# A change to a kernel

A Trainium2 kernel in raw Bass. Each change is traced through the code before it is run; then its result is given, and at the end why.

## The inputs

From the reference program:

~~~python
kernel_name = 'mk_vit_tower_d4_tok_img1024_r4_225faa'
~~~

The reference program's inputs, by name, type and shape:

~~~text
x: float32 [32, 3, 96, 96]
L0_tok_weight: float32 [256, 768]
L0_tok_class_token: float32 [1, 1, 256]
L0_tok_pos_embedding: float32 [1, 1, 256]
L0_attn_Wq: float32 [256, 256]
L0_attn_Wk: float32 [256, 256]
L0_attn_Wv: float32 [256, 256]
L0_attn_u: float32 [16, 16]
L0_attn_v: float32 [16, 16]
L0_attn_Wo: float32 [256, 256]
L0_attn_bo: float32 [256]
L0_ffn_w1: float32 [1024, 256]
L0_ffn_conv_w: float32 [1024, 1, 3]
L0_ffn_conv_b: float32 [1024]
L0_ffn_w2: float32 [256, 1024]
L1_attn_W1: float32 [256, 256]
L1_attn_b1: float32 [256]
L1_attn_W2: float32 [16, 256]
L1_attn_b2: float32 [16]
L1_attn_W3: float32 [16, 256]
L1_attn_b3: float32 [16]
L1_attn_A: float32 [256, 16]
L1_ffn_W1: float32 [4, 256, 1024]
L1_ffn_b1: float32 [4, 1024]
L1_ffn_W2: float32 [4, 1024, 256]
L1_ffn_b2: float32 [4, 256]
L1_ffn_Wu: float32 [256, 1]
L1_ffn_bu: float32 [1]
L2_attn_W_in: float32 [256, 1024]
L2_attn_conv_w: float32 [4, 1, 512]
L2_attn_conv_b: float32 [512]
L2_attn_W_x: float32 [512, 96]
L2_attn_W_dt: float32 [64, 512]
L2_attn_b_dt: float32 [512]
L2_attn_A_log: float32 [512, 16]
L2_attn_D: float32 [512]
L2_attn_W_out: float32 [512, 256]
L2_ffn_router_w: float32 [256, 16]
L2_ffn_gate_w: float32 [16, 256, 256]
L2_ffn_up_w: float32 [16, 256, 256]
L2_ffn_down_w: float32 [16, 256, 256]
L3_attn_w_ln1: float32 [256]
L3_attn_w_ln2: float32 [256]
L3_attn_W_qkvz: float32 [256, 3072]
L3_attn_W_ba: float32 [256, 16]
L3_attn_conv_w: float32 [2048, 4]
L3_attn_dt_bias: float32 [8]
L3_attn_A_log: float32 [8]
L3_attn_gate_norm_w: float32 [128]
L3_attn_W_out: float32 [1024, 256]
L3_attn_W_router: float32 [256, 8]
L3_attn_W_gate_e: float32 [8, 256, 128]
L3_attn_W_up_e: float32 [8, 256, 128]
L3_attn_W_down_e: float32 [8, 128, 256]
L3_ffn_w_ln1: float32 [256]
L3_ffn_Wq: float32 [256, 1024]
L3_ffn_Wkva: float32 [256, 64]
L3_ffn_Wkvb: float32 [32, 512]
L3_ffn_Wo: float32 [1024, 256]
L3_ffn_w_ln2: float32 [256]
L3_ffn_Wgate: float32 [256, 8]
L3_ffn_expert_bias: float32 [8]
L3_ffn_Wg: float32 [8, 256, 128]
L3_ffn_Wu: float32 [8, 256, 128]
L3_ffn_Wd: float32 [8, 128, 256]
L3_ffn_sWg: float32 [1, 256, 128]
L3_ffn_sWu: float32 [1, 256, 128]
L3_ffn_sWd: float32 [1, 128, 256]
~~~

## The kernel

This version passes the check below. Parts that the changes do not touch are left out, as marked.

~~~python
import math
from contextlib import ExitStack
import concourse.bass as bass
import numpy as np
from concourse import mybir
ALU = mybir.AluOpType
ACT = mybir.ActivationFunctionType
F32 = mybir.dt.float32
F32R = mybir.dt.float32r
BF16 = mybir.dt.bfloat16
U32 = mybir.dt.uint32
X = mybir.AxisListType.X
P = 128
B, S, D = 32, 37, 256
G = 3
TT = G * S
NT = 11
# ... lines 18 to 39 left out
    def sb(name, shape, dt=F32):
        return stack.enter_context(nc.sbuf_tensor(name, shape, dt))
# ... lines 42 to 44 left out
def chain(eng, sem, at=0):
    n = [0]
    def link(ins):
        n[0] += 1
        ins.then_inc(sem, 1)
        eng.wait_ge(sem, at + n[0] + 1)
    link.count = lambda: n[0]
# ... lines 52 to 56 left out
def norm_transpose(nc, name, h, xT, ident, eps, center, w_dram=None, w_plus=0.0, x_tok=None, turn=True,
                   loads=(), ahead=(), arms=()):
    with ExitStack() as stack:
        sb, ps = bufs(nc, stack)
# ... lines 61 to 68 left out
        half = sb(f"{name}_half", [TT, NT])
# ... lines 70 to 76 left out
        block = stack.enter_context(nc.Block())
# ... lines 78 to 129 left out
        def _(pool):
            for made in arms:
                arm(nc, made)
            for n, (a, b) in enumerate(halves):
                pool.wait_ge(s["var_ready"], n + 2)
                nc.gpsimd.tensor_tensor(rstd[:, a:b], var[:, a:b], half[:, a:b], ALU.pow).then_inc(s["rstd_ready"], 1)
# ... lines 136 to 172 left out
        sb, ps = bufs(nc, stack)
# ... lines 174 to 179 left out
        wq = sb("tok_wq", [P, NK, D], BF16)
# ... lines 181 to 186 left out
        add = sb("tok_addend", [TT, NT, D])
        pos = sb("tok_pos", [TT, D])
        ss = sb("tok_ssb", [TT, NT])
        ms = sb("tok_msb", [TT, NT])
        mx = sb("tok_mx", [TT, NT])
        half = sb("tok_halfb", [TT, NT])
        r = sb("tok_rb", [TT, NT])
        sc = sb("tok_sc", [TT, NT])
# ... lines 195 to 201 left out
        block = stack.enter_context(nc.Block())
        @block.sync
        def _(sp):
            sp.dma_start(w[:, :, :], d["tok_w"]).then_inc(s["tok_w_in"], 16)
            for g, (a, b) in enumerate(parts):
                for lo, hi in ROWS:
                    sp.dma_start(x[lo:hi, a:b, :], d["patches"][lo:hi, a:b, :]).then_inc(s[f"tok_x{g}"], 16)
            for lo, hi in ROWS:
                sp.dma_start(add[lo:hi, :, :], d["tok_addend"][lo:hi]).then_inc(s["tok_add_in"], 16)
                sp.dma_start(pos[lo:hi, :], d["tok_pos"][lo:hi]).then_inc(s["tok_add_in"], 16)
# ... lines 212 to 249 left out
            def turn(i):
                pe.wait_ge(s["tok_q_ready"], i + 2)
                if i >= 2:
                    pe.wait_ge(s["tok_qT"], i)
                for k in range(NK):
                    last = nc.tensor.transpose(pt[i % 2][:, k * P:k * P + TT], qb[:, i, k * P:(k + 1) * P],
                                               identb[0:TT, 0:TT])
                last.then_inc(s["tok_turned"], 1)
# ... lines 258 to 312 left out
            def add(i):
                dve.wait_ge(s["tok_mm"], i + 2)
                dve.wait_ge(s["tok_base"], i + 2)
                nc.vector.scalar_tensor_tensor(h[:, i, :], po[i % 2][0:TT, 0:D], inv[:, i:i + 1], h[:, i, :], ALU.mult,
                                               ALU.add).then_inc(s["tok_hdone"], 1)
# ... lines 318 to 341 left out
        sb, ps = bufs(nc, stack)
# ... lines 343 to 350 left out
        kx = sb("a_kx", [P, NP, 2, NT, S])
# ... lines 352 to 410 left out
            def _(pool):
                norm_pool(nc, pool, n, small)
                nc.gpsimd.memset(ones[:, :], 1.0).then_inc(n["ones"], 1)
                pool.wait_ge(n["x_dve"], NT - len(ACT_TILES))
                nc.gpsimd.memset(qm[:, :, :, :], 0.0).then_inc(n["zero_q"], 1)
                nc.gpsimd.memset(kx[:, :, :, :, :], 0.0).then_inc(n["zero_k"], 1)
                nc.gpsimd.memset(r0[:, :, T:T + 1], 0.0)
                nc.gpsimd.memset(vt[:, :, :, :, :, :], 0.0).then_inc(n["zero_v"], 1)
# ... lines 419 to 467 left out
            def seqs(x):
                return x.rearrange("p (t s j) -> p t s j", s=G, j=S)
# ... lines 470 to 523 left out
                def by_seq(x):
                    return x.rearrange("p (b j) -> p b j", j=S)
# ... lines 526 to 539 left out
                    nc.vector.tensor_tensor(at, at, tmp, ALU.add).then_inc(n["rot"], 1)
# ... lines 541 to 577 left out
                def turn(u):
                    pe.wait_ge(s["norm"], u + 1)
                    if u >= 2:
                        pe.wait_ge(s["pT"], u - 1)
                    for j in range(4):
                        last = nc.tensor.transpose(psT[0:PR, u % 2, j * TT:(j + 1) * TT],
                                                   flat2(e[:, u % 3, 2 * j:2 * j + 2, :]), ident[0:TT, 0:TT])
                    last.then_inc(s["turned"], 1)
# ... lines 586 to 631 left out
                def weights(u):
                    act.wait_ge(s["turned"], u + 1)
                    if u >= 2:
                        act.wait_ge(s["mix"], u - 1)
                    nc.scalar.activation(pT[:, u % 2, :, :].rearrange("p j t -> p (j t)"), psT[0:PR, u % 2, 0:4 * TT],
                                         ACT.Copy).then_inc(s["pT"], 1)
                def mixed(u):
                    act.wait_ge(s["mix"], u + 1)
                    if u >= 2:
                        act.wait_ge(s["out"], u - 1)
                    nc.scalar.activation(oT[:, u % 2, :], psM[:, 0:TT], ACT.Copy).then_inc(s["oT"], 1)
# ... lines 643 to 665 left out
                    nc.vector.tensor_tensor(four(mm), four(mm), part[0], ALU.add).then_inc(s["sc"], 1)
# ... lines 667 to 669 left out
                def normed(u):
                    dve.wait_ge(s["exp"], u + 1)
                    ee, total = e[:, u % 3, :, :], sm[:, u % 3, :]
                    link(nc.vector.tensor_reduce(total[:, HS:HG], ee[:, HS:HG, :], X, ALU.add))
                    link(nc.vector.reciprocal(total, total))
                    nc.vector.tensor_tensor(ee, ee, total.unsqueeze(2).broadcast_to([TT, HG, S]), ALU.mult
                                            ).then_inc(s["norm"], 1)
                def add(t):
                    dve.wait_ge(s["out"], 2 * t + 2)
                    nc.vector.tensor_tensor(h[:, t, :], h[:, t, :], psO[0:TT, 0:D], ALU.add).then_inc(s["h"], 1)
# ... lines 680 to 714 left out
        sb, ps = bufs(nc, stack)
# ... lines 716 to 731 left out
        mx = sb("f_mx", [TT, NT])
        sc = sb("f_sc", [TT, NT])
# ... lines 734 to 744 left out
        pm = ps("f_pm", [P, NCH, BANK])
# ... lines 746 to 751 left out
        block = stack.enter_context(nc.Block())
# ... lines 753 to 834 left out
        def _(pool):
            for u in range(2):
                nc.gpsimd.memset(hp[u][:, :, :], 0.0).then_inc(s["f_edge"], 1)
            for g, (a, b) in enumerate(groups):
                pool.wait_ge(s["f_bc2"], g + 2)
                nc.gpsimd.tensor_tensor(act1[:, 0:MP, a * TT:b * TT], act1[:, 0:MP, a * TT:b * TT],
                                        bc[:, a * TT:b * TT].unsqueeze(1).broadcast_to([P, MP, (b - a) * TT]), ALU.mult
                                        ).then_inc(s["f_scaled"], 1)
# ... lines 843 to 926 left out
            def add(g):
                for n in range(*groups[g]):
                    dve.wait_ge(s["f_out_mm"], n + 2)
                    nc.vector.scalar_tensor_tensor(h[:, n, :], pm[0:TT, n % NCH, 0:D], inv[:, n:n + 1], h[:, n, :],
                                                   ALU.mult, ALU.add).then_inc(s["f_hdone"], 1)
# ... lines 932 to 952 left out
    bias = sb(f"{name}_bias", [TT, n])
# ... lines 954 to 958 left out
        sb, ps = bufs(nc, stack)
# ... lines 960 to 967 left out
        (w, bias, _), loads = linear(sb, "gp", d["g_w"], W, d["g_bias"])
# ... lines 969 to 972 left out
        block = stack.enter_context(nc.Block())
# ... lines 974 to 979 left out
        def _(sp):
            for dst, src in loads:
                sp.dma_start(dst, src).then_inc(s["w_in"], 16)
            for dst, src, landed in ahead:
                sp.dma_start(dst, src).then_inc(landed, 16)
        @block.gpsimd
        def _(pool):
            norm_pool(nc, pool, s, small)
            for g, (a, b) in enumerate(GROUPS[:-1]):
                for t in range(a, b):
                    pool.wait_ge(s["out"], t + 1)
                    nc.gpsimd.tensor_tensor(h[:, t, :], h[:, t, :], ln[:, t, :], ALU.add)
# ... lines 992 to 1064 left out
def norm_dve(nc, dve, s, link, h, xn, small, eps, center, w=None, w_plus=0.0, scale=1.0):
    stats, mv, var, half, rstd, shift = small
# ... lines 1067 to 1100 left out
    stats, mv, var, half, rstd, shift = small
# ... lines 1102 to 1105 left out
    stats, mv, var, half, rstd, shift = small
# ... lines 1107 to 1134 left out
def normed_experts(nc, name, h, acc, xT, ident, eps, center, w_norm, w_plus, w_dram, E, U, FC, gated, layer, extra,
                   loads, up_bias=None, w0=None, w0_in=None):
    I = FC * P
# ... lines 1138 to 1146 left out
    L = E // U - 1
# ... lines 1148 to 1151 left out
    with ExitStack() as stack:
        sb, ps = bufs(nc, stack)
# ... lines 1154 to 1177 left out
        mx = sb(f"{name}_mx", [TT, NT])
# ... lines 1179 to 1193 left out
        block = stack.enter_context(nc.Block())
# ... lines 1195 to 1254 left out
        def _(pe):
# ... lines 1256 to 1267 left out
            def up(i, u, g, first=False):
                lo, hi = GROUPS[g]
                N = (hi - lo) * TT
# ... lines 1271 to 1338 left out
        def _(act):
            norm_act(nc, act, n, h, xn, small, center)
            act.wait_ge(n["armed"], 1)
            def weights(i, u):
                r, q = raw(i, u)
                act.wait_ge(s[f"w{r}"], (q + (r > 0)) * 16 + 1)
                if L:
                    act.wait_ge(s[f"used{u}"], i + 1)
                nc.scalar.activation(wh[u][:, :], w[r][:, :], ACT.Copy).then_inc(s[f"wh{r}"], 1)
            def main(i, u, m):
                g, f = divmod(m, FC)
                lo, hi = GROUPS[g]
                N = (hi - lo) * TT
# ... lines 1352 to 1413 left out
        def _(dve):
# ... lines 1415 to 1515 left out
            def unit(i, u, g, before):
                lo, hi = GROUPS[g]
                N = (hi - lo) * TT
# ... lines 1519 to 1565 left out
def turned_experts(nc, d, h, xT, ident, w0, w0_in):
    E, FC = 4, 8
    I = FC * P
# ... lines 1569 to 1572 left out
    TV = B * S
# ... lines 1574 to 1576 left out
    with ExitStack() as stack:
        sb, ps = bufs(nc, stack)
# ... lines 1579 to 1599 left out
        block = stack.enter_context(nc.Block())
# ... lines 1601 to 1610 left out
        def _(sp):
            sp.dma_start(wu[:, :, :], d["e_wu"]).then_inc(n["c_in"], 16)
            sp.dma_start(b1[:, :], d["e_b1"]).then_inc(n["c_in"], 16)
            sp.dma_start(rank[:, :, :, :], d["e_rank"]).then_inc(n["c_in"], 16)
            for e in range(1, E):
                sp.wait_ge(n["wl"], 4 * e)
                sp.dma_start(w0[:, :], d["e_w"][e]).then_inc(n["w_in"], 16)
        @block.gpsimd
        def _(pool):
            norm_pool(nc, pool, n, small)
            for e in range(E):
                for q in range(4):
                    at = slice(q * Q, (q + 1) * Q)
                    pool.wait_ge(n["wh"], 4 * e + q + 1)
                    nc.gpsimd.tensor_tensor(wl[e % 2][:, at], w0[:, at], wh[e % 2][:, at].bitcast(F32), ALU.subtract
                                            ).then_inc(n["wl"], 1)
# ... lines 1627 to 1700 left out
        def _(act):
# ... lines 1702 to 1719 left out
            def main(m):
                e, g = units[m // FC]
                N = COLS[g][1] - COLS[g][0]
# ... lines 1723 to 1727 left out
            def high(m):
                N = hid(m).stop - hid(m).start
# ... lines 1730 to 1746 left out
        def _(dve):
# ... lines 1748 to 1766 left out
            def by_seq(x, lo, hi):
                return x[:, lo:hi].rearrange("p (s j) -> p s j", j=S)
# ... lines 1769 to 1791 left out
            def low(m):
                N = hid(m).stop - hid(m).start
# ... lines 1794 to 1824 left out
        sb, ps = bufs(nc, stack)
# ... lines 1826 to 1842 left out
def stage_scan(nc, d, h, xT, ident):
    DI, R, N, K = 512, 64, 16, 4
    C = DI // P
    SP = S + K - 1
    NB = (B + 1) // NCH
    W = C * CH
    with ExitStack() as stack:
        sb, ps = bufs(nc, stack)
# ... lines 1851 to 1856 left out
        with ExitStack() as inner:
# ... lines 1858 to 1878 left out
            def _(sp):
                sp.wait_ge(s["s_dbl"], NCH + 1)
                for t in range(NCH):
                    for m in range(2):
                        sp.dma_start(bc_dram[t, :, m, :], xdbl[R + m * N:R + (m + 1) * N, t * CH:(t + 1) * CH]
                                     ).then_inc(s["s_bc_out"], 16)
                sp.wait_ge(s["s_bc_out"], 6 * 16 + 1)
# ... lines 1886 to 1911 left out
            def _(act):
                nc.scalar.activation(a[:, :, :], a[:, :, :], ACT.Exp).then_inc(s["s_a_exp"], 1)
                def first_tap(c):
# ... lines 1915 to 1917 left out
                    nc.scalar.activation(acc[c % 2][:, :, :], xp[c % 2][:, :, 0:S], ACT.Identity, scale=cw[:, c, 0:1],
                                         bias=cb[:, c:c + 1]).then_inc(s["s_tap0"], 1)
# ... lines 1920 to 1944 left out
            def _(pool):
                for n in range(2):
                    nc.gpsimd.memset(xp[n][:, :, :], 0.0).then_inc(s["s_edge"], 1)
                for t in range(NCH):
                    pool.wait_ge(s["s_u"], t + 2)
                    lf, ef = (flat2(x[:, t, :, :]) for x in (ln, e))
                    nc.gpsimd.tensor_tensor(lf, lf, ef, ALU.subtract).then_inc(s["s_log"], 1)
# ... lines 1952 to 2004 left out
        with ExitStack() as inner:
            sb2, ps2 = bufs(nc, inner)
            HC, YB, DB = 2, 6, 4
            HW = HC * CH
# ... lines 2009 to 2022 left out
            zero = sb2("c_zerob", [P, HW // S])
# ... lines 2024 to 2030 left out
            def slot(t, n):
                bank, half = divmod(n - done[t], 2)
                return po[0:TT, bank, half * D:(half + 1) * D]
            def wide(ap):
# ... lines 2035 to 2056 left out
            def _(act):
                act.wait_ge(s["c_zero"], 2)
                for k, (u, n) in enumerate(at):
# ... lines 2060 to 2062 left out
                    for c in range(HC):
                        last = nc.scalar.activation(da[k % 2][:, c * CH:(c + 1) * CH], delta[:, t, c0 + c, :], ACT.Exp,
                                                    scale=a[:, n, c0 + c:c0 + c + 1])
# ... lines 2066 to 2095 left out
            def _(pe):
                def project(t, n):
# ... lines 2098 to 2128 left out
                def add(n):
                    t = max(x for x in range(NCH) if done[x] <= n)
                    dve.wait_ge(s["c_out_mm"], min(n + 2 - (n - done[t]) % 2, done[t + 1]) + 1)
                    nc.vector.tensor_tensor(h[:, n, :], h[:, n, :], slot(t, n), ALU.add).then_inc(s["c_out"], 1)
# ... lines 2133 to 2191 left out
def capacity_experts(nc, d, x, xT, layer, tables, w, w_in, w_dram, h, ident):
    E, F, J = 16, 2, 3
    I = F * P
# ... lines 2195 to 2198 left out
    w_r, bias_r, _ = layer
    iota, base, sel, ranks, token = tables
    with ExitStack() as stack:
        sb, ps = bufs(nc, stack)
# ... lines 2203 to 2209 left out
        mx = sb("mt_mx", [TT, NT])
# ... lines 2211 to 2218 left out
        one = sb("mt_one", [2 * E, T])
# ... lines 2220 to 2222 left out
        rows = sb("mt_rowsb", [P, J, E], U32)
# ... lines 2224 to 2240 left out
        turned = [pu[0][:, 0, :], pu[0][:, 1, :], pu[1][:, 0, :]]
        block = stack.enter_context(nc.Block())
# ... lines 2243 to 2245 left out
        def _(sp):
            def weights(e):
                if e >= RB:
                    sp.wait_ge(s["me_split"], e - RB + 2)
                sp.dma_start(w[e % RB][:, :], w_dram[e]).then_inc(w_in[e % RB], 16)
# ... lines 2251 to 2328 left out
        def _(pe):
# ... lines 2330 to 2356 left out
            def turn(e):
# ... lines 2358 to 2410 left out
        def _(dve):
            link = chain(dve, s["mt_v"])
            wide = [TT, NT, E]
# ... lines 2414 to 2523 left out
        sb, _ = bufs(nc, stack)
# ... lines 2525 to 2552 left out
def stage_delta(nc, d, h, xT, ident):
    HK, HV, DK, K = 4, 8, 128, 4
    CV = 2 * HK + HV
# ... lines 2556 to 2559 left out
    with ExitStack() as stack:
        sb, ps = bufs(nc, stack)
        mix = sb("d_mix", [P, CV, T])
# ... lines 2563 to 2565 left out
        half = sb("d_half", [TT, HV])
# ... lines 2567 to 2576 left out
        with ExitStack() as inner:
# ... lines 2578 to 2608 left out
            def _(sp):
                for c in range(2, CV):
                    sp.wait_ge(s["dc_lo"], c)
                    sp.dma_start(w[c % 2][:, :], d["d_w_qkv"][ORDER[c]]).then_inc(s[f"dc_w{c % 2}"], 16)
            @block.tensor
            def _(pe):
                def project(c):
# ... lines 2616 to 2767 left out
        with ExitStack() as inner:
            sb2, ps2 = bufs(nc, inner)
            s = late
            pT = sb2("d_pT", [TT, NT, HV, TT])
# ... lines 2772 to 2779 left out
            W = HV * TT
# ... lines 2781 to 2797 left out
            wide = [TT, HV, TT]
            deep = [TT, HV, DK]
            split = [x[0:B].rearrange("b h i j -> (b h) (i j)").rearrange("(g p) n -> g p n", g=2)
                     for x in (a_dram, t_dram)]
            def heads(p):
# ... lines 2803 to 2914 left out
            def _(pe):
# ... lines 2916 to 2979 left out
                def project(i):
# ... lines 2981 to 3018 left out
            def _(act):
# ... lines 3020 to 3041 left out
                def squares(i):
                    act.wait_ge(s["do_o_mm"], i + 2)
                    act.wait_ge(s["do_ms"], i + 1)
                    nc.scalar.activation(sq, heads(po), ACT.Square).then_inc(s["do_sq"], 1)
# ... lines 3046 to 3051 left out
                for n in range(NCH):
                    act.wait_ge(s["da_bt_mm"], n + 2)
                    lo, hi = GROUPS[n]
                    src = pd[1][0:2 * HV, n, 0:(hi - lo) * TT] if n < 2 else pk[1][0:2 * HV, 0, 0:(hi - lo) * TT]
                    nc.scalar.activation(bT[:, lo * TT:hi * TT], src, ACT.Copy).then_inc(s["da_bt"], 1)
                for i in range(NT):
# ... lines 3058 to 3060 left out
                    nc.scalar.activation(ex[i % 2].rearrange("p (o h) x -> p o (h x)", o=2),
                                         pd[i % 2][0:TT, :, 0:W2], ACT.Exp).then_inc(s["da_exp"], 1)
# ... lines 3063 to 3068 left out
                nc.scalar.activation(wo, wo, ACT.Copy, scale=gw[:, 0:1]).then_inc(s["do_wo"], 1)
# ... lines 3070 to 3078 left out
            def _(dve):
# ... lines 3080 to 3087 left out
                def products(i):
                    dve.wait_ge(s["da_mask"], i + 2)
                    dve.wait_ge(s["da_kk_mm"], i + 2)
                    if i >= AM:
                        dve.wait_ge(s[f"da_out{i % AM}"], i // AM * G * 2 * 16 + 1)
# ... lines 3093 to 3131 left out
                def gate(i):
# ... lines 3133 to 3136 left out
                    nc.vector.tensor_tensor(core, zs[n % ZR], heads(po), ALU.mult).then_inc(s["do_g"], 1)
# ... lines 3138 to 3146 left out
                def norm(i):
# ... lines 3148 to 3151 left out
                def add(i):
                    dve.wait_ge(s["do_out_mm"], i + 2)
                    nc.vector.tensor_tensor(h[:, i, :], h[:, i, :], pz[0:TT, 0, 0:D], ALU.add).then_inc(s["do_h"], 1)
# ... lines 3155 to 3182 left out
        sb, ps = bufs(nc, stack)
# ... lines 3184 to 3200 left out
    same = a // S == b // S
# ... lines 3202 to 3206 left out
def latent_attention(nc, d, h, r, xT, ident):
    H, HD, LAT = 16, 64, 32
    C = H * HD // P
    GG = H * LAT // P
    TV = B * S
    COLS = [(0, 4 * TT), (4 * TT, 8 * TT), (8 * TT, TV)]
    E1, E2 = 1e-5, 1e-5
    RING = 3
    JOBS = C + 1
    with ExitStack() as stack:
        sb, ps = bufs(nc, stack)
        n = fresh(nc, stack, " ".join(f"lp_{x}" for x in (
            NORM_SEMS + " fold_in in neg_in zero fold_mm fold wv_mm wv mm raw rot lat_mm lat one_var one_rstd one_shift "
# ... lines 3220 to 3232 stand in the diff
            small = norm_small(sb2, "lp")
            mean = small[1]
            one = [sb2(f"lp_one{k}", [TT, NT]) for k in range(3)]
            wn = sb2("lp_wn", [P, KC])
            wq = sb2("lp_wq", [P, KC, H * HD])
            wkva = sb2("lp_wkva", [P, KC, P])
            wqT = sb2("lp_wqT", [P, GG, D])
            wkb = sb2("lp_wkb", [P, GG, P])
            wo = sb2("lp_wo", [P, GG, D])
            tab = sb2("lp_tab", [P, 2, S])
            raw = [sb2(f"lp_raw{k}", [P, TV]) for k in range(RING)]
            sw = [sb2(f"lp_sw{k}", [P, TV]) for k in range(RING)]
            pt = ps2("lp_pt", [P, KC * NCH, BANK])
            pm = ps2("lp_pm", [P, 2, BANK])
            block = inner.enter_context(nc.Block())
            @block.sync
            def _(sp):
                for dst, src in ((wqT[:, :, :], "l_wqT"), (wkb[:, :, :], "l_wkb"), (wo[:, :, :], "l_wo")):
                    sp.dma_start(dst, d[src]).then_inc(n["fold_in"], 16)
                sp.dma_start(wn[:, :], d["l_ln1"]).then_inc(n["w_loaded"], 16)
                for dst, src in ((wkva[:, :, :], "l_wkva"), (wq[:, :, :], "l_wq"), (tab[:, :, :], "l_tab")):
                    sp.dma_start(dst, d[src]).then_inc(n["in"], 16)
                sp.dma_start(neg[:, :], d["l_neg"]).then_inc(n["neg_in"], 16)
                sp.wait_ge(n["zero"], 1)
                for j in range(JOBS):
                    sp.wait_ge(n["raw"], j + 1)
                    if j >= RING:
                        sp.wait_ge(n["rot"], j - RING + 1)
                    for a in (32, 48, 96, 112):
                        b = a + 16 if a % 32 == 0 else a - 16
                        sp.dma_start(sw[j % RING][a:a + 16, :], raw[j % RING][b:b + 16, :]
                                     ).then_inc(n[f"swap{j % RING}"], 16)
                sp.wait_ge(n["neg_in"], 16)
            @block.gpsimd
            def _(pool):
# ... lines 3268 to 3273 stand in the diff
            @block.tensor
            def _(pe):
                pe.wait_ge(n["fold_in"], 48)
                for k in range(KC):
                    for g in range(GG):
                        last = nc.tensor.matmul(pm[:, k, g * P:(g + 1) * P], wqT[:, g, k * P:(k + 1) * P],
# ... lines 3280 to 3283 left out
                for j in range(JOBS):
                    for g, (lo, hi) in enumerate(COLS):
# ... lines 3286 to 3292 left out
                        elif g == 0:
                            pe.wait_ge(n["raw"], j - 1)
                        for k in range(KC):
                            w = wkva[:, k, :] if j == 0 else wq[:, k, (j - 1) * P:j * P]
                            last = nc.tensor.matmul(pt[:, j % 2 * NCH + g, 0:hi - lo], w, xT[:, k, lo:hi],
                                                    start=(k == 0), stop=(k == KC - 1))
                    last.then_inc(n["mm"], 1)
                    if j == 1:
                        for g in range(GG):
                            last = nc.tensor.matmul(pm[:, g // 2, g % 2 * D:(g % 2 + 1) * D], wkb[:, g, :], wo[:, g, :],
                                                    start=True, stop=True)
                            if g % 2:
                                last.then_inc(n["wv_mm"], 1)
# ... lines 3306 to 3315 stand in the diff
                norm_act(nc, act, n, h, xn, small, True)
                act.wait_ge(n["in"], 48)
                for k in range(KC):
# ... lines 3319 to 3326 stand in the diff
                    act.wait_ge(n["turned"], KC * (g + 1))
                    nc.scalar.activation(xT[:, 1, a * TT:b * TT], pt[:, KC * g + 1, 0:(b - a) * TT], ACT.Copy,
                                         scale=wn[:, 1:2]).then_inc(n["xt_act"], 1)
                def raws(j):
                    act.wait_ge(n["mm"], j + 1)
                    if j >= RING:
                        act.wait_ge(n["rot"], j - RING + 1)
                    src = pt[:, j % 2 * NCH:(j % 2 + 1) * NCH, :]
                    out = raw[j % RING]
                    nc.scalar.activation(out[:, 0:8 * TT].rearrange("p (g t) -> p g t", g=2), src[:, 0:2, 0:4 * TT],
                                         ACT.Copy)
                    nc.scalar.activation(out[:, 8 * TT:TV], src[:, 2, 0:TV - 8 * TT], ACT.Copy).then_inc(n["raw"], 1)
                def branch(t):
                    nc.scalar.activation(r[:, t, :], h[:, t, :], ACT.Identity, scale=one[1][:, t:t + 1],
                                         bias=one[2][:, t:t + 1]).then_inc(n["r"], 1)
                for j in range(JOBS):
                    raws(j)
                    if j == 1:
                        for b in range(2):
                            act.wait_ge(n["wv_mm"], b + 1)
                            nc.scalar.activation(wvo[:, 2 * b:2 * b + 2, :].rearrange("p g x -> p (g x)"), pm[:, b, :],
                                                 ACT.Copy).then_inc(n["wv"], 1)
# ... lines 3349 to 3359 stand in the diff
            @block.vector
            def _(dve):
                link = chain(dve, n["v"], -1)
                norm_dve(nc, dve, n, link, h, xn, small, E1 * E2, True, wn, 0.0, 1.0 + E2)
                for g, (a, b) in enumerate(GROUPS):
                    dve.wait_ge(n["turned"], KC * g + 1)
# ... lines 3366 to 3372 left out
                def by_seq(x):
                    return x.rearrange("p (b j) -> p b j", j=S)
# ... lines 3375 to 3531 stand in the diff
        E = 8
        layer, iota, loads = router(sb, "lr", d["l_router"], d["l_bias"], d["m_iota"][:, 0:E], E)
# ... lines 3534 to 3537 left out
        sb, _ = bufs(nc, stack)
# ... lines 3539 to 3541 left out
def layout_mla(i, o):
# ... lines 3543 to 3545 left out
    pairs = np.concatenate([np.arange(0, 32, 2), np.arange(1, 32, 2)])
    order = np.concatenate([np.arange(32), 32 + pairs])
    wq = i["L3_ffn_Wq"].reshape(D, 16, 64)[:, :, order]
# ... lines 3549 to 3555 stand in the diff
    for j in range(4):
        wkb[j, :, :, j] = kvb[:, heads[:, j]].transpose(2, 1, 0)
    o["l_wkb"] = wkb.reshape(P, 4, P)
    o["l_wo"] = i["L3_ffn_Wo"].reshape(16, 64, D)[heads, :32].transpose(1, 2, 0, 3).reshape(P, 4, D)
    freq = 1.0 / 100000.0 ** (np.arange(0, 32, 2, dtype=np.float32) / 32)
    p = np.arange(P)
    rope = (p % 64 >= 32)[:, None]
# ... lines 3563 to 3571 stand in the diff
    shared = np.concatenate([up_cols(i[f"L3_ffn_s{n}"]) for n in ("Wg", "Wu", "Wd")], 2)
    o["l_w_e"] = np.concatenate([shared, routed], 0)
def on_normed(name, *parts):
    def stage(nc, d, h, xT, ident):
        with ExitStack() as stack:
            sb, _ = bufs(nc, stack)
            r = sb(f"{name}_r", [TT, NT, D])
            norm_transpose(nc, f"{name}_ln", h, xT, ident, 1e-5, True, x_tok=r, turn=False)
# ... lines 3580 to 3599 left out
    add = np.zeros((B + 1, S, D), f)
# ... lines 3601 to 3607 left out
def build(nc, d, out, stages=None, h0=None):
    with ExitStack() as stack:
        sb, _ = bufs(nc, stack)
        h = sb("h", [TT, NT, D])
        xT = sb("xT", [P, KC, T + 1])
        ident = sb("ident", [P, P])
# ... lines 3614 to 3619 left out
            def _(pool):
                nc.gpsimd.memset(xT[:, :, T:], 0.0)
                nc.gpsimd.memset(ident[:, :], 0.0).then_inc(s["start_zero"], 1)
                pool.wait_ge(s["start_zero"], 2)
                nc.gpsimd.affine_select(out=ident[:, :], in_=ident[:, :], compare_op=ALU.not_equal, fill=1.0,
                                        base=0, pattern=[[-1, P]], channel_multiplier=1).then_inc(s["start_ident"], 1)
                pool.wait_ge(s["start_ident"], 2)
            if h0 is not None:
                @block.sync
                def _(sp):
                    sp.dma_start(h[:, :, :], h0).then_inc(s["start_h0"], 16)
                    sp.wait_ge(s["start_h0"], 17)
# ... lines 3632 to 3634 left out
        with ExitStack() as s1:
            s = sems(nc, s1, "out_written")
            block = s1.enter_context(nc.Block())
            flat = out.rearrange("b s d -> (b s) d")
            @block.sync
            def _(sp):
# ... lines 3641 to 3645 left out
                for lo, hi in ((0, 64), (64, rest)):
                    sp.dma_start(flat[n * TT + lo:n * TT + hi, :], h[lo:hi, n, :]).then_inc(s["out_written"], 16)
# ... lines 3648 to 3660 left out
~~~

## The check

Each version is built for the chip and then run in the instruction-level simulator with its race detector on. The run must end, and the outputs must be finite and agree with the reference within bounds. A version can fail by a data race, a semaphore race, a deadlock, NaN or inf, wrong values, a read of memory that it has not written, or a refusal by the build. The simulator fills memory that was never written with NaN and refuses most reads of bytes that still belong to an earlier tile.

## Change 1, to the kernel above

~~~diff
--- before.py
+++ after.py
@@ -3220,13 +3220,13 @@
             "r " + " ".join(f"swap{k}" for k in range(RING))).split()))
         n = {k[3:]: v for k, v in n.items()}
         s = fresh(nc, stack, " ".join(f"la_{x}" for x in (
-            "s_mm sc v max exp norm turned pT mix oT out h").split()))
+            "s_mm sc v zero max exp norm turned pT mix oT out h").split()))
         s = {k[3:]: v for k, v in s.items()}
-        q = sb("l_q", [P, C, TV])
+        q = sb("l_q", [P, B * C * S + S])
         kx = sb("l_kx", [P, TV])
-        lat = sb("l_latb", [TT, NT, LAT])
+        lat = sb("l_latb", [HD + S, B, LAT])
         wvo = sb("l_wvo", [P, GG, D])
-        neg = sb("l_negb", [TT, TT])
+        neg = sb("l_negb", [TT, S])
         with ExitStack() as inner:
             sb2, ps2 = bufs(nc, inner)
             xn = sb2("lp_xn", [TT, NT, D])
@@ -3268,6 +3268,7 @@
                 for k in range(RING):
                     last = nc.gpsimd.memset(sw[k][:, :], 0.0)
                 last.then_inc(n["zero"], 1)
+                nc.gpsimd.memset(q[:, B * C * S:], 0.0)
                 norm_pool(nc, pool, n, small)
                 pool.wait_ge(n["one_var"], 1)
                 nc.gpsimd.tensor_tensor(one[1][:, :], one[0][:, :], small[3][:, :], ALU.pow).then_inc(n["one_rstd"], 1)
@@ -3306,10 +3307,9 @@
                     if j == 4:
                         pe.wait_ge(n["rot"], 1)
                         pe.wait_ge(n["wv"], 2)
-                        for t in range(NT):
-                            R = min(TT, TV - t * TT)
-                            last = nc.tensor.transpose(pm[0:R, 0, t * LAT:(t + 1) * LAT], kx[0:LAT, t * TT:t * TT + R],
-                                                       ident[0:LAT, 0:LAT])
+                        for b in range(B):
+                            last = nc.tensor.transpose(pm[0:S, b // 16, b % 16 * LAT:(b % 16 + 1) * LAT],
+                                                       kx[0:LAT, b * S:(b + 1) * S], ident[0:LAT, 0:LAT])
                         last.then_inc(n["lat_mm"], 1)
             @block.scalar
             def _(act):
@@ -3319,8 +3319,8 @@
                     act.wait_ge(n["fold_mm"], k + 1)
                     for b in range(2):
                         nc.scalar.activation(
-                            wq[:, k, b * 512:(b + 1) * 512].rearrange("p (j a x) -> p a j x", a=2, x=HD)[:, :, :, 0:LAT],
-                            pm[:, k, b * 256:(b + 1) * 256].rearrange("p (a j x) -> p a j x", a=2, x=LAT), ACT.Copy
+                            wq[:, k, :].rearrange("p (j c a x) -> p a c j x", c=2, a=2, x=HD)[:, b, :, :, 0:LAT],
+                            pm[:, k, b * 256:(b + 1) * 256].rearrange("p (c j x) -> p c j x", c=2, x=LAT), ACT.Copy
                         ).then_inc(n["fold"], 1)
                 act.wait_ge(n["w_ready"], 1)
                 for g, (a, b) in enumerate(GROUPS):
@@ -3349,11 +3349,10 @@
                         act.wait_ge(n["one_shift"], 1)
                     if j == 4:
                         act.wait_ge(n["lat_mm"], 1)
-                        L = NT - 1
-                        nc.scalar.activation(lat[:, 0:L, :].rearrange("p t x -> p (t x)"), pm[0:TT, 0, 0:L * LAT],
-                                             ACT.Copy)
-                        nc.scalar.activation(lat[0:TV - L * TT, L, :], pm[0:TV - L * TT, 0, L * LAT:NT * LAT], ACT.Copy
-                                             ).then_inc(n["lat"], 1)
+                        for a in range(0, 2 * HD, HD):
+                            last = nc.scalar.activation(lat[a:a + S, :, :].rearrange("p (g b) x -> p g (b x)", g=2),
+                                                        pm[0:S, :, :], ACT.Copy)
+                        last.then_inc(n["lat"], 1)
                     if 2 <= j < 8:
                         for t in range(2 * (j - 2), min(2 * (j - 1), NT)):
                             branch(t)
@@ -3375,157 +3374,176 @@
                 cos, sin = (tab[:, k:k + 1, :].broadcast_to([P, B, S]) for k in range(2))
                 dve.wait_ge(n["in"], 48)
                 def target(j):
-                    return kx[:, :] if j == 0 else q[:, j - 1, :]
+                    if j == 0:
+                        return by_seq(kx[:, :])
+                    return q[:, 0:B * C * S].rearrange("p (b c j) -> p c b j", c=C, j=S)[:, j - 1, :, :]
                 def turned(j):
                     dve.wait_ge(n[f"swap{j % RING}"], 64 * (j // RING + 1))
                     link(nc.vector.tensor_tensor(by_seq(sw[j % RING][:, :]), by_seq(sw[j % RING][:, :]), sin, ALU.mult))
-                    nc.vector.tensor_tensor(target(j), target(j), sw[j % RING][:, :], ALU.add).then_inc(n["rot"], 1)
+                    nc.vector.tensor_tensor(target(j), target(j), by_seq(sw[j % RING][:, :]), ALU.add).then_inc(n["rot"], 1)
                 for j in range(JOBS):
                     dve.wait_ge(n["raw"], j + 1)
-                    link(nc.vector.tensor_tensor(by_seq(target(j)), by_seq(raw[j % RING][:, :]), cos, ALU.mult))
+                    link(nc.vector.tensor_tensor(target(j), by_seq(raw[j % RING][:, :]), cos, ALU.mult))
                     if j:
                         turned(j - 1)
                 turned(JOBS - 1)
         with ExitStack() as inner:
             sb2, ps2 = bufs(nc, inner)
-            U = 2 * NT
-            sc = sb2("la_scb", [TT, 2, 2, 4, TT])
-            e = sb2("la_eb", [TT, 3, 2, 4, TT])
-            pT = sb2("la_pTb", [TT, 2, 2, 4, TT])
-            mx = sb2("la_mx", [TT, 2, 8])
-            nmx = sb2("la_nmx", [TT, 2, 8])
-            total = sb2("la_total", [TT, 3, 8])
-            oT = sb2("la_oTb", [P, 2, 2 * TT])
+            U = B // 4
+            NG = 3
+            m = sb2("la_mb", [TT, 2, 4 * NG, 2, S])
+            e = sb2("la_eb", [TT, 2, 4 * NG, 2, HD])
+            pT = sb2("la_pTb", [HD + S, 2, NG * TT])
+            mx = sb2("la_mx", [TT, 2, 8 * NG])
+            total = sb2("la_total", [TT, 2, 8 * NG])
+            oT = sb2("la_oTb", [P, 2, GG, G, S])
             psS = ps2("la_psS", [P, 4, BANK])
             psT = ps2("la_psT", [P, 2, BANK])
             psM = ps2("la_psM", [P, BANK])
             psO = ps2("la_psO", [P, BANK])
             block = inner.enter_context(nc.Block())
-            def rows(u):
-                return min(TT, TV - u // 2 * TT)
+            def seqs(t):
+                return min(G, B - t * G)
             @block.tensor
             def _(pe):
                 def scores(u):
-                    R, lo = rows(u), u // 2 * TT
                     if u >= 2:
                         pe.wait_ge(s["sc"], u - 1)
-                    for j in range(4):
-                        c = u % 2 * 4 + j
+                    for i in range(4):
+                        b = 4 * u + i
+                        for g in range(NG):
+                            for a in range(2):
+                                at, lo = slice(a * HD, (a + 1) * HD), b * C * S + g * TT
+                                last = nc.tensor.matmul(
+                                    psS[0:TT, u % 2 * 2 + a, (i * NG + g) * S:(i * NG + g + 1) * S], q[at, lo:lo + TT],
+                                    kx[at, b * S:(b + 1) * S], start=True, stop=True)
+                    last.then_inc(s["s_mm"], 1)
+                def turn(b):
+                    u, i = divmod(b, 4)
+                    pe.wait_ge(s["norm"], u + 1)
+                    if b >= 2:
+                        pe.wait_ge(s["pT"], b - 1)
+                    for g in range(NG):
+                        src = e[:, u % 2, i * NG + g, :, :].rearrange("p a j -> p (a j)")[:, 0:HD + S]
+                        last = nc.tensor.transpose(psT[0:HD + S, b % 2, g * TT:(g + 1) * TT], src, ident[0:TT, 0:TT])
+                    last.then_inc(s["turned"], 1)
+                def mix(b):
+                    t, i = divmod(b, G)
+                    pe.wait_ge(s["pT"], b + 1)
+                    if i == 0 and t:
+                        pe.wait_ge(s["oT"], t)
+                    for r4 in range(4):
                         for a in range(2):
-                            at = slice(a * HD, (a + 1) * HD)
-                            last = nc.tensor.matmul(psS[0:R, u % 2 * 2 + a, j * R:(j + 1) * R], q[at, c, lo:lo + R],
-                                                    kx[at, lo:lo + R], start=True, stop=True)
-                    last.then_inc(s["s_mm"], 1)
-                def turn(u):
-                    R = rows(u)
-                    pe.wait_ge(s["norm"], u + 1)
-                    for a in range(2):
-                        if u:
-                            pe.wait_ge(s["pT"], 2 * u + a - 1)
-                        for j in range(4):
-                            last = nc.tensor.transpose(psT[0:R, a, j * R:(j + 1) * R], e[0:R, u % 3, a, j, 0:R],
-                                                       ident[0:R, 0:R])
-                        last.then_inc(s["turned"], 1)
-                def mix(u):
-                    R, t = rows(u), u // 2
-                    pe.wait_ge(s["pT"], 2 * u + 2)
-                    if u:
-                        pe.wait_ge(s["oT"], u)
-                    for j in range(4):
-                        last = nc.tensor.matmul(psM[j * LAT:(j + 1) * LAT, 0:2 * R], lat[0:R, t, :],
-                                                pT[0:R, u % 2, :, j, 0:R], start=True, stop=True)
+                            last = nc.tensor.matmul(
+                                psM[r4 * LAT:(r4 + 1) * LAT, (2 * i + a) * 2 * S:(2 * i + a + 1) * 2 * S],
+                                lat[a * HD:a * HD + S, b, :], pT[a * HD:a * HD + S, b % 2, r4 * 2 * S:(r4 + 1) * 2 * S],
+                                start=True, stop=True)
                     last.then_inc(s["mix"], 1)
-                def project(u):
-                    R, t, half = rows(u), u // 2, u % 2
-                    pe.wait_ge(s["oT"], u + 1)
-                    if half == 0 and t:
+                def project(t):
+                    R = seqs(t) * S
+                    pe.wait_ge(s["oT"], t + 1)
+                    if t:
                         pe.wait_ge(s["h"], t)
-                    for a in range(2):
-                        last = nc.tensor.matmul(psO[0:R, 0:D], oT[:, half, a * R:(a + 1) * R], wvo[:, 2 * half + a, :],
-                                                start=(half == 0 and a == 0), stop=(half == 1 and a == 1))
+                    for k in range(GG):
+                        last = nc.tensor.matmul(psO[0:R, 0:D], oT[:, t % 2, k, :, :].rearrange("p s j -> p (s j)")[:, 0:R],
+                                                wvo[:, k, :], start=(k == 0), stop=(k == GG - 1))
                     last.then_inc(s["out"], 1)
-                for u in range(U + 4):
-                    if u < U:
-                        scores(u)
-                    if 0 <= u - 3 < U:
-                        mix(u - 3)
-                    if 0 <= u - 4 < U:
-                        project(u - 4)
-                    if 0 <= u - 2 < U:
-                        turn(u - 2)
+                scores(0)
+                scores(1)
+                turn(0)
+                turn(1)
+                for b in range(B):
+                    if b % 4 == 0 and b // 4 + 2 < U:
+                        scores(b // 4 + 2)
+                    mix(b)
+                    if b + 2 < B:
+                        turn(b + 2)
+                    if b % G == G - 1 and b >= 2 * G - 1:
+                        project(b // G - 1)
+                for t in range((B - 1) // G - 1, NT):
+                    project(t)
             @block.scalar
             def _(act):
                 def exps(u):
-                    R = rows(u)
                     act.wait_ge(s["max"], u + 1)
-                    if u >= 3:
-                        act.wait_ge(s["turned"], 2 * u - 4)
-                    for a in range(2):
-                        for j in range(4):
-                            i = 4 * a + j
-                            last = nc.scalar.activation(e[0:R, u % 3, a, j, 0:R], sc[0:R, u % 2, a, j, 0:R], ACT.Exp,
-                                                        scale=HD ** -0.5, bias=nmx[0:R, u % 2, i:i + 1],
-                                                        accum_out=total[0:R, u % 3, i:i + 1])
-                    last.then_inc(s["exp"], 1)
-                def weights(u):
-                    R = rows(u)
+                    if u == 0:
+                        act.wait_ge(s["zero"], 1)
                     if u >= 2:
-                        act.wait_ge(s["mix"], u - 1)
-                    for a in range(2):
-                        act.wait_ge(s["turned"], 2 * u + a + 1)
-                        nc.scalar.activation(pT[0:R, u % 2, a, :, 0:R],
-                                             psT[0:R, a, 0:4 * R].rearrange("p (j t) -> p j t", t=R), ACT.Copy
-                                             ).then_inc(s["pT"], 1)
-                def mixed(u):
-                    R = rows(u)
-                    act.wait_ge(s["mix"], u + 1)
-                    if u >= 2:
-                        act.wait_ge(s["out"], u - 1)
-                    nc.scalar.activation(oT[:, u % 2, 0:2 * R], psM[:, 0:2 * R], ACT.Copy).then_inc(s["oT"], 1)
-                for u in range(U + 4):
-                    if 0 <= u - 3 < U:
-                        mixed(u - 3)
-                    if 0 <= u - 2 < U:
-                        weights(u - 2)
-                    if u < U:
-                        exps(u)
+                        act.wait_ge(s["turned"], 4 * (u - 1))
+                    nc.scalar.activation(e[:, u % 2, :, :, 0:S].rearrange("p x a j -> p (x a) j"),
+                                         m[:, u % 2, :, :, :].rearrange("p x a j -> p (x a) j"), ACT.Exp,
+                                         scale=HD ** -0.5).then_inc(s["exp"], 1)
+                def weights(b):
+                    act.wait_ge(s["turned"], b + 1)
+                    if b >= 2:
+                        act.wait_ge(s["mix"], b - 1)
+                    nc.scalar.activation(pT[:, b % 2, :], psT[0:HD + S, b % 2, 0:NG * TT], ACT.Copy
+                                         ).then_inc(s["pT"], 1)
+                def mixed(t):
+                    k = seqs(t)
+                    act.wait_ge(s["mix"], t * G + k)
+                    if t >= 2:
+                        act.wait_ge(s["out"], t - 1)
+                    nc.scalar.activation(oT[:, t % 2, :, 0:k, :].rearrange("p g s j -> p s g j"),
+                                         psM[:, 0:k * GG * S].rearrange("p (s g j) -> p s g j", g=GG, j=S), ACT.Copy
+                                         ).then_inc(s["oT"], 1)
+                exps(0)
+                weights(0)
+                weights(1)
+                exps(1)
+                for b in range(B):
+                    if b + 2 < B:
+                        weights(b + 2)
+                    if b % 4 == 2 and b // 4 + 2 < U:
+                        exps(b // 4 + 2)
+                    if b % G == G - 1 or b == B - 1:
+                        mixed(b // G)
+            @block.gpsimd
+            def _(pool):
+                nc.gpsimd.memset(e[:, :, :, :, :], 0.0).then_inc(s["zero"], 1)
             @block.vector
             def _(dve):
                 link = chain(dve, s["v"], -1)
                 def softmax(u):
-                    R = rows(u)
                     dve.wait_ge(s["s_mm"], u + 1)
                     if u >= 2:
                         dve.wait_ge(s["exp"], u - 1)
-                    wide = [R, 2, 4, R]
+                    mm = m[:, u % 2, :, :, :]
+                    flat = mm.rearrange("p x a j -> p (x a) j")
                     nc.vector.tensor_tensor(
-                        sc[0:R, u % 2, :, :, 0:R],
-                        psS[0:R, u % 2 * 2:u % 2 * 2 + 2, 0:4 * R].rearrange("p a (j t) -> p a j t", t=R),
-                        neg[0:R, 0:R].unsqueeze(1).unsqueeze(1).broadcast_to(wide), ALU.add).then_inc(s["sc"], 1)
+                        mm, psS[0:TT, u % 2 * 2:u % 2 * 2 + 2, 0:4 * NG * S].rearrange("p a (x j) -> p x a j", j=S),
+                        neg[:, :].unsqueeze(1).unsqueeze(1).broadcast_to([TT, 4 * NG, 2, S]), ALU.add
+                    ).then_inc(s["sc"], 1)
                     dve.wait_ge(s["sc"], u + 1)
-                    link(nc.vector.tensor_reduce(mx[0:R, u % 2, :].rearrange("p (a j) -> p a j", a=2),
-                                                 sc[0:R, u % 2, :, :, 0:R], X, ALU.max))
-                    nc.vector.tensor_scalar(nmx[0:R, u % 2, :], mx[0:R, u % 2, :], -HD ** -0.5, None, ALU.mult
+                    top = mx[:, u % 2, :]
+                    link(nc.vector.tensor_reduce(top, flat, X, ALU.max))
+                    nc.vector.tensor_tensor(flat, flat, top.unsqueeze(2).broadcast_to([TT, 8 * NG, S]), ALU.subtract
                                             ).then_inc(s["max"], 1)
                 def normed(u):
-                    R = rows(u)
                     dve.wait_ge(s["exp"], u + 1)
-                    tot = total[0:R, u % 3, :]
+                    tot = total[:, u % 2, :]
+                    ee = e[:, u % 2, :, :, 0:S].rearrange("p x a j -> p (x a) j")
+                    link(nc.vector.tensor_reduce(tot, ee, X, ALU.add))
                     link(nc.vector.reciprocal(tot, tot))
-                    ee = e[0:R, u % 3, :, :, 0:R].rearrange("p a j t -> p (a j) t")
-                    nc.vector.tensor_tensor(ee, ee, tot.unsqueeze(2).broadcast_to([R, 8, R]), ALU.mult
+                    nc.vector.tensor_tensor(ee, ee, tot.unsqueeze(2).broadcast_to([TT, 8 * NG, S]), ALU.mult
                                             ).then_inc(s["norm"], 1)
                 def add(t):
-                    R = rows(2 * t)
-                    dve.wait_ge(s["out"], 2 * t + 2)
+                    R = seqs(t) * S
+                    dve.wait_ge(s["out"], t + 1)
                     nc.vector.tensor_tensor(r[0:R, t, :], r[0:R, t, :], psO[0:R, 0:D], ALU.add).then_inc(s["h"], 1)
-                for u in range(U + 5):
-                    if u < U:
-                        softmax(u)
-                    if 0 <= u - 1 < U:
-                        normed(u - 1)
-                    if u >= 5 and u % 2 == 1 and (u - 5) // 2 < NT:
-                        add((u - 5) // 2)
+                softmax(0)
+                normed(0)
+                softmax(1)
+                normed(1)
+                for b in range(B):
+                    if b % 4 == 0 and b // 4 + 2 < U:
+                        softmax(b // 4 + 2)
+                    if b % G == G - 1 and b >= 2 * G - 1:
+                        add(b // G - 1)
+                    if b % 4 == 3 and b // 4 + 2 < U:
+                        normed(b // 4 + 2)
+                for t in range((B - 1) // G - 1, NT):
+                    add(t)
 def stage_moe4(nc, d, h, xT, ident, acc):
     with ExitStack() as stack:
         sb, ps = bufs(nc, stack)
@@ -3549,7 +3567,7 @@
     o["l_wq"] = cols(wq.reshape(D, 1024), KC)
     wkva = i["L3_ffn_Wkva"][:, order]
     o["l_wkva"] = cols(np.concatenate([wkva, wkva], 1), KC)
-    heads = np.array([[8 * (g // 2) + 2 * j + g % 2 for j in range(4)] for g in range(4)])
+    heads = np.array([[4 * j + 2 * (g % 2) + g // 2 for j in range(4)] for g in range(4)])
     o["l_wqT"] = wq[:, heads, 0:32].transpose(2, 3, 1, 0).reshape(P, 4, D)
     kvb = i["L3_ffn_Wkvb"].reshape(32, 16, 32)
     wkb = np.zeros((4, 32, 4, 4, 32), f)
@@ -3563,9 +3581,8 @@
     ang = np.arange(S)[None, :] * freq[p % 16][:, None]
     sign = np.where(p % 32 < 16, -1, 1)[:, None]
     o["l_tab"] = np.stack([np.where(rope, np.cos(ang), 1), np.where(rope, sign * np.sin(ang), 0)], 1).astype(f)
-    pos, seq = np.arange(TT) % S, np.arange(TT) // S
-    counts = (seq[:, None] == seq[None, :]) & (pos[None, :] <= pos[:, None])
-    o["l_neg"] = np.where(counts, 0, -1e30).astype(f)
+    pos = np.arange(TT) % S
+    o["l_neg"] = np.where(np.arange(S)[None, :] <= pos[:, None], 0, -1e30).astype(f)
     o["l_router"] = cols(i["L3_ffn_Wgate"], KC)
     o["l_bias"] = rep(i["L3_ffn_expert_bias"])
     routed = np.concatenate([up_cols(i[f"L3_ffn_{n}"]) for n in ("Wg", "Wu", "Wd")], 2)
~~~

### Trace

1. Hunks in order.
 - Setup: semaphore `zero` added. `q` becomes [128, 9509], sequence-major with a 37-column pad. `lat` becomes [101, 32, 32] and `neg` [111, 37].
 - Pool: memset of the `q` pad.
 - PE: 32 transposes of `kx` into both banks of `pm`.
 - Act fold: new column order in `wq`.
 - Act: `lat` copied to partitions 0 and 64.
 - DVE: `target(j)` is a strided 3-D view.
 - Attention block: U=8 units of 4 sequences and NG=3. New `m`, `e`, `pT`, `mx`, `total`, `oT`; PSUM is 4+2+1+1 banks. All four engine programs are rewritten.
 - Layout: `heads` and `l_neg`.

2. Space. The persistent buffers grow by 148 + 2688 − 296 = 2540 B. In the attention block `m` is 7104, `e` 12288, `pT` 2664, `oT` 3552, and `mx` and `total` 192 each, 25992 B together. The old `sc`, `e`, `pT` and `oT` alone were 26640 B. The printed part of the preparation block is about 110 KB, plus `h`, `r`, `xT` and `ident` at about 33 KB. The remaining buffers are unseen, and the growth is small. PSUM is 6+2 banks, then 8 banks.

3. Is the pad of `q` written before it is read? For b=31, g=2 the read starts at 31·296+222=9398 and ends at 9509, so it touches 9472..9508. `nc.gpsimd.memset(q[:, B * C * S:], 0.0)` writes exactly those. It carries no increment, but it stands before `norm_pool` and the incremented `one_rstd` op, and the reader is in the next Block. Whether Block exit alone orders it is not printed. The `gp` stage's Pool adds into `h` also carry no increment of their own. For b<31 the ninth chunk is the next sequence's chunk 0, which is finite and whose result is never used.

4. Transposes of `kx`. b=0 writes `pm[0:37, 0, 0:32]`, b=16 writes bank 1 columns 0:32, and b=31 writes bank 1 columns 480:512. Does bank 1 still hold unread `wvo` sums? `pe.wait_ge(n["wv"], 2)` covers both copies, and `rot>=1` covers `kx`. The Act copy reads [37, 2, 512] and writes 16·32=512 per half at partitions 0 and 64, both legal starts. Partitions 37..63 of `lat` stay unwritten, and `mix` reads only `a*HD:a*HD + S`.

5. Fold order. `pm` columns run by g, j, x with g=2a+c. Half b holds g=2b and 2b+1, hence a=b and c=0,1. The destination `(j c a x)` is head 4j+2c+a. The new `heads[g][j] = 4*j + 2*(g%2) + g//2` gives the same number. Each `fold` increment now touches all of `wq`'s columns for one k, where it touched one half before. The PE wait on `fold` is in omitted lines, so nothing is concluded from it.

6. `target(j)`: `(b c j) -> p c b j` indexed at j−1 yields [128, 32, 37], matching `by_seq(raw)`, `cos` and `sw`. For j=0 it is `by_seq(kx)`. Shapes agree.

7. Scores. For u=0, i=0, g=0, a=0 the output is `psS[0:111, 0, 0:37]`. The last is columns 407:444, within 512. The two row halves use separate banks. Rows are c_local·37+query and columns are keys, so `l_neg` by row%37 is the right causal mask. `scores(2)` waits sc>=1, which frees banks 0 and 1.

8. Softmax and exp. `m` is [111, 12, 2, 37]; the PSUM view `p x a j` and the broadcast mask agree, with one PSUM input. The DVE waits on its own `sc`, then links the reduction before the subtract. `softmax(2)` waits exp>=1, releasing m[0]. `exps(2)` waits turned>=4, meaning turns 0..3 finished with e[0]. `mx` and `total` reuse is covered by the same chains.

9. Padding of `e`. A transpose reads 101 of 128 values, including j=37..63 of a=0. Who writes them? The Pool memset does, and `act.wait_ge(s["zero"], 1)` precedes exp 0. PE's `norm` wait follows exp, so the zeroing is ordered before the read. Exp and the normalising multiply touch only 0:S, so the zeros survive.

10. `turn(b)` writes psT bank b%2, 333 columns. From b=2 it waits pT>=b−1, so copy b−2 is done. `weights(b)` waits mix>=b−1 before rewriting pT. At b=31 these are pT>=30 and mix>=30, as required.

11. `mix`. Operands are [37, 32] and [37, 74], both at partition 0 or 64, and output is 32 partitions at 32·r4. Columns are (2i+a)·74, ending at 444. Parity gives head 4·r4+2·cpar+a, group 2a+cpar, equal to `heads`. Every matmul starts and stops alone, so cleared bits harm no sum.

12. Do a=0 and a=1 collide? They use row tiles 0 and 64 and write the same psM bank and the same quadrant, back to back. The Trainium skill's PSUM page says the chip does not permit simultaneous writes from different row tiles to one bank, and measured an error at four or more columns. This is a hazard on silicon: queue order is not enough across row tiles. In memory terms the columns are disjoint (0:74 against 74:148), and the tensor engine page says MATMULs start and end in program order. Whether the simulator's detector models row-tile overlap within one engine is not settled by any printed line. It stays open as the main risk.

13. `mixed`. For t=0 it waits mix>=3; for t=10, k=2 and mix>=32. From t=2 it waits out>=t−1, freeing oT[t%2]. PE at i==0 waits oT>=t before rewriting psM, so Act and PE do not share that bank in time. `project(10)` reads 74 columns, exactly those written. psO is guarded by h>=t, and `add` by out>=t+1.

14. Deadlock?
 - Start: softmax 0, exp 0, normed 0, turns 0 and 1, weights 0 and 1, exp 1, normed 1. Each wait is already supplied.
 - b=2: `turn(4)` needs norm 2, and `exps(2)` needs max 3 from DVE b=0 and turned 4.
 - b=3: `normed(2)` needs exp 3.
 - b=5: `project(0)` needs oT 1 from Act b=2, then DVE adds.
 - b=11: `add(2)` precedes `normed(4)`. PE reaches `project(2)` after `turn(13)`, which needs norm 4 from DVE b=7.
 - b=29: `project(8)`. The tails run 9 and 10 on both engines, giving 11 outs and 11 adds.
No cycle.

15. Each semaphore has one incrementing engine, and thresholds match the new counts: `turned` and `pT` 32, `oT` and `out` 11. No semaphore race appears.

16. Weighing. Values, bounds, initialisation and waits close on the printed lines. The riskiest new access is the pair of row-tile matmuls into psM. Its columns are disjoint and issue from one in-order engine, though the bank rule stands against it on hardware. If the detector models that rule, the failure is B on the first `mix`. The riskiest new read, the padding of `e`, is closed by the `zero` wait. A pass is forecast with modest confidence.

Verdict before the run: it passes the check (chance of passing: 60 in 100).

### Result

The version failed with a data race.

~~~text
PsumBankConflict: PSUM bank conflict (core 0): PE WRITE(la_psM) and the earlier PE WRITE(la_psM) both use PSUM bank 6, partitions 0-31, and nothing orders them: the earlier instruction is PE instruction #5211 and engine PE is only synchronized with PE instructions through #5183. PSUM collision: two Tensor Engine matmuls from different row tiles (stationary operands at SBUF partitions 0 and 64, tiling mode 64x32) write the same PSUM bank quadrant (partitions 0-31 and 0-31) without ordering. The PE array runs different row tiles of one tiling mode concurrently; on trn2 this is NRT error 1004 (PSUM_COLLISION) at 4 or more fp32 columns per matmul and silently wrong sums at 1-2 columns.
Prior Instruction I-15891 :  PE Matmult wait:S[la_pT]>=1 out=[dt.float32@la_psM_set:[[512, 32], [1, 74]]] in=[dt.float32@la_pTb_set:[[666, 37], [1, 74]], dt.float32@l_latb_set:[[1024, 37], [1, 32]]] start_tensor_calc=True stop_tensor_calc=True tile_size=(64, 32) tile_position=(0, 0) 
Current Instruction I-15892 :  PE Matmult out=[dt.float32@la_psM_set+74:[[512, 32], [1, 74]]] in=[dt.float32@la_pTb_set+42624:[[666, 37], [1, 74]], dt.float32@l_latb_set+65536:[[1024, 37], [1, 32]]] start_tensor_calc=True stop_tensor_calc=True tile_size=(64, 32) tile_position=(64, 0) 
~~~

## Trying a fix

Step 12 found it: the `mix` matmuls for `a` 0 and 1 use row tiles 0 and 64 and both write `la_psM`, bank 6, partitions 0-31. PE is synchronized only through #5183, before #5211. Every tile switch needs a completion wait, since no bank is spare.

~~~diff
--- before.py
+++ after.py
@@ -3433,11 +3433,13 @@
                     if i == 0 and t:
                         pe.wait_ge(s["oT"], t)
-                    for r4 in range(4):
-                        for a in range(2):
+                    for a in range(2):
+                        if b or a:
+                            pe.wait_ge(s["mix"], 2 * b + a)
+                        for r4 in range(4):
                             last = nc.tensor.matmul(
                                 psM[r4 * LAT:(r4 + 1) * LAT, (2 * i + a) * 2 * S:(2 * i + a + 1) * 2 * S],
                                 lat[a * HD:a * HD + S, b, :], pT[a * HD:a * HD + S, b % 2, r4 * 2 * S:(r4 + 1) * 2 * S],
                                 start=True, stop=True)
-                    last.then_inc(s["mix"], 1)
+                        last.then_inc(s["mix"], 1)
                 def project(t):
                     R = seqs(t) * S
@@ -3477,10 +3479,10 @@
                     act.wait_ge(s["turned"], b + 1)
                     if b >= 2:
-                        act.wait_ge(s["mix"], b - 1)
+                        act.wait_ge(s["mix"], 2 * (b - 1))
                     nc.scalar.activation(pT[:, b % 2, :], psT[0:HD + S, b % 2, 0:NG * TT], ACT.Copy
                                          ).then_inc(s["pT"], 1)
                 def mixed(t):
                     k = seqs(t)
-                    act.wait_ge(s["mix"], t * G + k)
+                    act.wait_ge(s["mix"], 2 * (t * G + k))
                     if t >= 2:
                         act.wait_ge(s["out"], t - 1)
~~~

Each half of `mix(b)` now waits for the preceding half to complete, so row tiles 0 and 64 never write `psM` unordered, including across `b`. `mix` ends at 64, and both Act thresholds are doubled to match. The new waits look only at earlier PE work, so they add no cycle; space is unchanged. `scores` already splits its row tiles by bank. The remaining risk is a later fault hidden by this one, such as the uncounted memset of the `q` pad. Chance of passing: 85 in 100.

The patched version passed the check.

The pass confirms that completion waits between the row-tile halves clear the fault; the patched version was not run on a chip. This cures it and gives up overlap of the two row tiles. "Every tile switch needs a completion wait" is too strong: another quadrant would also satisfy the reported rule. The doubled Act thresholds were not tested alone. No other printed place needs mending: `scores` puts its row tiles in separate banks.

## Why change 1 failed

The PSUM page of the Trainium skill leaves it to software to keep different row tiles from writing one bank at the same time. Before the change, `lat[0:R, t, :]` always started at partition 0, so `mix` used one row tile. A chip would be harmed: the page measured error 1004 at 4 or more fp32 columns, and each matmul here writes 74. The patched version also keeps the stricter per-bank rule.

The trace in hindsight. Step 12 found the exact pair and the rule, then declined to conclude: "It stays open as the main risk". It set disjoint columns and in-order starts and ends against the rule. Neither helps. The rule is by bank and quadrant, and 0:74 and 74:148 share both. The tensor engine page describes row tiles starting about 4 ns apart and running concurrently, so ordered starts and ends still leave the writes overlapping.

The printed code sufficed: `a * HD` gives row tiles 0 and 64, `r4 * LAT` does not depend on `a`, and no `wait_ge` lies inside the loops.

Step 16 then forecast a pass although the main risk was unresolved, and again counted disjoint columns and the in-order engine in its favour. Step 11's remark on cleared bits is true but answers a different question. The `q` pad of step 3 raised no fault when the patched version ran.

Three smaller statements are loose. Step 1 says all four engine programs are rewritten, but the old attention block had no Pool program, so three are rewritten and one is added. Step 2's 110 KB is reached only with `q`, `kx`, `lat`, `wvo` and `neg` counted in; the printed buffers of the preparation block alone are about 60 KB. Step 5 says that each `fold` copy now touches all of `wq`'s columns for one `k`. The copy ranges over the whole width, but it writes only 256 of the 1024 columns, as many as before.

To carry over. When matmuls with no completion wait between them take their operands from different row tiles, such as those at partitions 0 and 64 here, compare their output banks and 32-partition quadrants. Within one tiling mode, disjoint columns and PE issue order do not separate them; a wait on completion, another bank or, by the reported rule, another quadrant does.
